# A change to a kernel

A Trainium2 kernel in Tile. Each change is traced through the code before it is run; then its result is given, and at the end why.

## The inputs

From the reference program:

~~~python
kernel_name = 'mk_xattn_seq_d2_seqx_r4_999e5a'
~~~

The reference program's inputs, by name, type and shape:

~~~text
x: float32 [1, 2048, 256]
ctx_768: float32 [1, 1601, 192]
L0_xattn_W_proj: float32 [192, 256]
L0_xattn_b_proj: float32 [256]
L0_xattn_g_state: float32 [256]
L0_xattn_beta_state: float32 [256]
L0_xattn_g_input: float32 [256]
L0_xattn_beta_input: float32 [256]
L0_xattn_g_out: float32 [256]
L0_xattn_beta_out: float32 [256]
L0_xattn_W_u: float32 [512, 256]
L0_xattn_b_u: float32 [256]
L0_xattn_W_r: float32 [512, 256]
L0_xattn_b_r: float32 [256]
L0_xattn_W_n: float32 [512, 256]
L0_xattn_b_n: float32 [256]
L1_xattn_ln1_g: float32 [256]
L1_xattn_ln1_b: float32 [256]
L1_xattn_ln2_g: float32 [256]
L1_xattn_ln2_b: float32 [256]
L1_xattn_ln3_g: float32 [256]
L1_xattn_ln3_b: float32 [256]
L1_xattn_sa_wq: float32 [256, 256]
L1_xattn_sa_bq: float32 [256]
L1_xattn_sa_wk: float32 [256, 256]
L1_xattn_sa_bk: float32 [256]
L1_xattn_sa_wv: float32 [256, 256]
L1_xattn_sa_bv: float32 [256]
L1_xattn_sa_wo: float32 [256, 256]
L1_xattn_sa_bo: float32 [256]
L1_xattn_ca_wq: float32 [256, 256]
L1_xattn_ca_bq: float32 [256]
L1_xattn_ca_wk: float32 [256, 192]
L1_xattn_ca_bk: float32 [256]
L1_xattn_ca_wv: float32 [256, 192]
L1_xattn_ca_bv: float32 [256]
L1_xattn_ca_wo: float32 [256, 256]
L1_xattn_ca_bo: float32 [256]
L1_xattn_mlp_w1: float32 [1024, 256]
L1_xattn_mlp_b1: float32 [1024]
L1_xattn_mlp_w2: float32 [256, 1024]
L1_xattn_mlp_b2: float32 [256]
~~~

## The kernel

This version passes the check below.

~~~python
from contextlib import ExitStack
import concourse.bass as bass
import concourse.tile as tile
from concourse import mybir
from concourse._compat import with_exitstack
from concourse.masks import make_identity
F32 = mybir.dt.float32
AF = mybir.ActivationFunctionType
ALU = mybir.AluOpType
AX = mybir.AxisListType
PSUM = bass.MemoryType.PSUM
P = 128
S = 2048
D = 256
L = 1601
C = 192
CK = 96
HEADS = 16
HD = 16
HP = 32
G = 4
DP = HEADS * HP
FF = 1024
NT = S // P
QB = 512
NQB = S // QB
EPS = 1e-5
_COLS = {}
_n = 0
for _name, _w in (
    ("b_proj", 2), ("g_state", 2), ("beta_state", 2), ("g_input", 2), ("beta_input", 2), ("b_r", 2),
    ("ln1_g", 2), ("ln1_b", 2), ("ln2_g", 2), ("ln2_b", 2), ("ln3_g", 2), ("ln3_b", 2),
    ("sa_bq", 4), ("sa_bk", 4), ("ca_bq", 4), ("ca_bk", 4), ("mlp_b1", 8),
):
    _COLS[_name] = (_n, _w)
    _n += _w
NCOLS = _n
_ROWS = {}
_n = 0
for _name, _w in (
    ("b_proj", D), ("b_u", D), ("b_n", D), ("g_out", D), ("beta_out", D),
    ("sa_bv", DP), ("sa_bo", D), ("ca_bv", DP), ("ca_bo", D), ("mlp_b2", D),
):
    _ROWS[_name] = (_n, _w)
    _n += _w
NROWS = _n
def chunks(n, step):
    return [(i, min(step, n - i)) for i in range(0, n, step)]
def even_blocks(n, parts):
    out, at = [], 0
    for i in range(parts):
        w = n // parts + (i < n % parts)
        out.append((at, w))
        at += w
    return out
@with_exitstack
def xattn_kernel(
    ctx: ExitStack,
    tc: tile.TileContext,
    x, xT, ctxT, cols, rows,
    w_proj, w_u, w_r, w_n,
    sa_wq, sa_wk, sa_wv, sa_wo,
    ca_wq, ca_wk, ca_wv, ca_wo,
    mlp_w1, mlp_w2,
    out,
):
    nc = tc.nc
    const = ctx.enter_context(tc.tile_pool(name="const", bufs=1))
    small = ctx.enter_context(tc.tile_pool(name="small", bufs=2))
    w_prep = tc.alloc_tile_pool(name="w_prep", bufs=1, side="right")
    p0 = tc.alloc_tile_pool(name="p0", bufs=1, side="right")
    l0 = ExitStack()
    pa = l0.enter_context(tc.tile_pool(name="pa", bufs=1, side="right"))
    ctx_sb = pa.tile([CK, 2, L], F32, name="ctx_sb")
    w_proj_sb = pa.tile([CK, 2, D], F32, name="w_proj_sb")
    nc.sync.dma_start(w_proj_sb, w_proj.rearrange("(c p) n -> p c n", p=CK))
    for n0, nw in even_blocks(L, 4):
        nc.sync.dma_start(
            ctx_sb[:, :, n0 : n0 + nw],
            ctxT.rearrange("(c p) n -> p c n", p=CK)[:, :, n0 : n0 + nw],
        )
    cols_sb = const.tile([P, NCOLS], F32, name="cols_sb")
    nc.scalar.dma_start(cols_sb, cols)
    first_rows = _ROWS["sa_bv"][0]
    rows_sb = const.tile([P, NROWS - first_rows], F32, name="rows_sb")
    rows_of = {False: (rows_sb, first_rows)}
    ident = const.tile([P, P], F32, name="ident")
    make_identity(nc, ident)
    res = const.tile([P, NT, D], F32, name="res")
    def col(name, i):
        at, _ = _COLS[name]
        return cols_sb[:, at + i : at + i + 1]
    def row(name, p=P):
        at, w = _ROWS[name]
        t, base = rows_of[at < first_rows]
        return t[:p, at - base : at - base + w]
    def load_weights(pool, w, p, name, queue=nc.gpsimd):
        k, n = w.shape
        t = pool.tile([p, k // p, n], F32, name=name)
        queue.dma_start(t, w.rearrange("(c p) n -> p c n", p=p))
        return t
    def load_compact(pool, w, p, name, queue=nc.gpsimd):
        k, n = w.shape
        stage = w_prep.tile([p, k // p, n], F32, name="stage")
        queue.dma_start(stage, w.rearrange("(c p) n -> p c n", p=p))
        t = pool.tile([p, k // p, D], F32, name=name)
        for c in range(k // p):
            nc.gpsimd.tensor_copy(
                t[:, c, :].rearrange("p (h w) -> p h w", w=HD),
                stage[:, c, :].rearrange("p (h w) -> p h w", w=HP)[:, :, :HD],
            )
        return t
    def norm_stats(mv, src, t):
        st = small.tile([P, 6], F32, name="bn_st", bufs=4)
        nc.vector.bn_stats(st, src)
        nc.vector.bn_aggr(mv[:, t, :], st)
    def inverse_root(var, name, n=4, bufs=2, keep=None):
        keep = keep or kept
        v, y, a = (small.tile([P, n], F32, name=f"{name}_{x}", bufs=bufs) for x in "vya")
        i32 = mybir.dt.int32
        keep(nc.vector.tensor_scalar_add(v, var, EPS))
        keep(
            nc.vector.tensor_scalar(
                y.bitcast(i32), v.bitcast(i32), -0.5, float(0x5F3759DF), ALU.mult, ALU.add
            )
        )
        for _ in range(3):
            keep(nc.gpsimd.tensor_mul(a, y, y))
            keep(nc.gpsimd.tensor_mul(a, a, v))
            keep(nc.gpsimd.tensor_scalar(a, a, -0.5, 1.5, ALU.mult, ALU.add))
            keep(nc.gpsimd.tensor_mul(y, y, a))
        return y
    LC = chunks(L, P)
    l0_rows = p0.tile([P, first_rows], F32, name="l0_rows")
    rows_of[True] = (l0_rows, 0)
    routed = p0.tile([P, NT, D], F32, name="routed")
    mv_r = p0.tile([P, NT, 2], F32, name="mv_r")
    mv_x = p0.tile([P, NT, 2], F32, name="mv_x")
    pw = l0.enter_context(tc.tile_pool(name="pw", bufs=2, side="right"))
    xT_sb = pa.tile([P, 2, S], F32, name="xT_sb")
    tokT = pa.tile([P, 2, L], F32, name="tokT")
    tok = pa.tile([P, len(LC), D], F32, name="tok")
    for c in range(2):
        nc.sync.dma_start(xT_sb[:, c, :], xT[c * P : (c + 1) * P, :])
    nc.sync.dma_start(l0_rows, rows[:first_rows].partition_broadcast(P))
    for t4 in range(4):
        nc.sync.dma_start(
            res[:, t4 * 4 : (t4 + 1) * 4, :],
            x[t4 * QB : (t4 + 1) * QB, :].rearrange("(t p) d -> p t d", p=P),
        )
    w_u_sb = load_weights(p0, w_u, P, "w_u_sb", nc.sync)
    w_r_sb = load_weights(p0, w_r, P, "w_r_sb", nc.sync)
    w_n_sb = load_weights(p0, w_n, P, "w_n_sb", nc.sync)
    nc.sync.dma_start(rows_sb, rows[first_rows:].partition_broadcast(P))
    sa_wk_sb = load_compact(w_prep, sa_wk, P, "sa_wk_sb", nc.sync)
    sa_wv_sb = load_compact(w_prep, sa_wv, P, "sa_wv_sb", nc.sync)
    ca_wk_sb = load_compact(w_prep, ca_wk, CK, "ca_wk_sb", nc.sync)
    ca_wv_sb = load_compact(w_prep, ca_wv, CK, "ca_wv_sb", nc.sync)
    ps_s = l0.enter_context(tc.tile_pool(name="ps_s", bufs=1, space=PSUM))
    ps = tc.alloc_tile_pool(name="ps_tok", bufs=4, space=PSUM)
    warm = pa.tile([P, QB], F32, name="warm")
    nc.vector.memset(warm, 0.0)
    pt = ps.tile([P, QB], F32, name="tok_ps")
    for _ in range(3):
        nc.tensor.matmul(pt, warm[:, :P], warm, start=True, stop=True)
    for n0, nw in even_blocks(L, 4):
        for m in range(2):
            pt = ps.tile([P, QB], F32, name="tok_ps")
            for c in range(2):
                nc.tensor.matmul(
                    pt[:, :nw],
                    w_proj_sb[:, c, m * P : (m + 1) * P],
                    ctx_sb[:, c, n0 : n0 + nw],
                    start=(c == 0),
                    stop=(c == 1),
                )
            nc.scalar.activation(
                tokT[:, m, n0 : n0 + nw], pt[:, :nw], AF.Identity, bias=col("b_proj", m)
            )
    def l0_scores(t):
        sc = ps_s.tile([P, 4 * QB], F32, name="l0_sc")
        for n0, nw in chunks(L, QB):
            for c in range(2):
                nc.tensor.matmul(
                    sc[:, n0 : n0 + nw],
                    xT_sb[:, c, t * P : (t + 1) * P],
                    tokT[:, c, n0 : n0 + nw],
                    start=(c == 0),
                    stop=(c == 1),
                )
        nmx = small.tile([P, 1], F32, name="l0_nmx")
        nc.vector.tensor_reduce(nmx, sc[:, :L], AX.X, ALU.max, negate=True)
        nc.vector.tensor_scalar_mul(nmx, nmx, 1.0 / 16.0)
        pr = pw.tile([P, L], F32, name="l0_p")
        den = small.tile([P, 1], F32, name="l0_den")
        nc.scalar.activation(
            pr, sc[:, :L], AF.Exp, bias=nmx, scale=1.0 / 16.0, accum_out=den
        )
        rden = small.tile([P, 1], F32, name="l0_rden")
        nc.vector.reciprocal(rden, den)
        return pr, rden
    got = l0_scores(0)
    for i, (k0, kw) in enumerate(LC):
        pt = ps.tile([P, QB], F32, name="tok_ps")
        for c in range(2):
            nc.tensor.matmul(
                pt[:kw, :D],
                ctx_sb[:, c, k0 : k0 + kw],
                w_proj_sb[:, c, :],
                start=(c == 0),
                stop=(c == 1),
            )
        nc.vector.tensor_add(tok[:kw, i, :], pt[:kw, :D], row("b_proj", kw))
    ps.release()
    ps_t = l0.enter_context(tc.tile_pool(name="ps_t", bufs=3, space=PSUM))
    ps_r = l0.enter_context(tc.tile_pool(name="ps_r", bufs=1, space=PSUM))
    def l0_values(t, pr, rden):
        pT = pw.tile([P, len(LC), P], F32, name="l0_pT")
        for c0, cw in chunks(len(LC), 4):
            tp = ps_t.tile([P, 4, P], F32, name="l0_tp")
            for i in range(cw):
                k0, kw = LC[c0 + i]
                nc.tensor.transpose(tp[:kw, i, :], pr[:, k0 : k0 + kw], ident)
            full = [i for i in range(cw) if LC[c0 + i][1] == P]
            if full:
                if c0 >= 8:
                    nc.vector.tensor_copy(pT[:, c0 : c0 + len(full), :], tp[:, : len(full), :])
                else:
                    nc.scalar.copy(pT[:, c0 : c0 + len(full), :], tp[:, : len(full), :])
            for i in range(len(full), cw):
                kw = LC[c0 + i][1]
                nc.vector.tensor_copy(pT[:kw, c0 + i, :], tp[:kw, i, :])
        rp = ps_r.tile([P, D], F32, name="l0_rp")
        for i, (k0, kw) in enumerate(LC):
            nc.tensor.matmul(
                rp,
                pT[:kw, i, :],
                tok[:kw, i, :],
                start=(i == 0),
                stop=(i == len(LC) - 1),
            )
        nc.vector.tensor_scalar_mul(routed[:, t, :], rp, rden)
        norm_stats(mv_r, routed[:, t, :], t)
        norm_stats(mv_x, res[:, t, :], t)
    pend = (0, *got)
    for t in range(1, NT):
        got = l0_scores(t)
        l0_values(*pend)
        pend = (t, *got)
    l0_values(*pend)
    l0.close()
    def kept(ins):
        tc.keep_in_program_order(ins)
        return ins
    def mm(out_, lhsT, rhs, **kw):
        kept(nc.tensor.matmul(out_, lhsT, rhs, **kw))
    def transpose(out_, in_):
        kept(nc.tensor.transpose(out_, in_, ident))
    KCS = {"sa": chunks(S, P), "ca": chunks(L, P)}
    WV = HD + 1
    VW = HEADS * WV + HP - WV
    def heads(ap, w):
        return ap.rearrange("p (h w) -> p h w", w=w)
    def load_wo(pool, w, name):
        t = pool.tile([P, G // 2, D], F32, name=name)
        v = w.rearrange("(pr hf j w) n -> hf j w pr n", hf=2, j=4, w=HP)
        for hf in range(2):
            for j in range(4):
                r = j * HP + hf * HD
                nc.gpsimd.dma_start(t[r : r + HD, :, :], v[hf, j, :HD])
        return t
    ps_row = ctx.enter_context(tc.tile_pool(name="ps_row", bufs=7, space=PSUM))
    ps_av = ctx.enter_context(tc.tile_pool(name="ps_av", bufs=1, space=PSUM))
    def bank():
        return ps_row.tile([P, QB], F32, name="bank")
    sa_pool = tc.alloc_tile_pool(name="sa_pool", bufs=1)
    hT_sa = sa_pool.tile([P, 2, S], F32, name="hT_sa")
    k_sa = sa_pool.tile([P, G, S], F32, name="k_sa")
    v_sa = sa_pool.tile([P, len(KCS["sa"]), VW], F32, name="v_sa")
    kt, vt, wqs, wos = {"sa": k_sa}, {"sa": v_sa}, {}, {}
    wqs["sa"] = load_compact(sa_pool, sa_wq, P, "sa_wq_sb")
    wos["sa"] = load_wo(sa_pool, sa_wo, "sa_wo_sb")
    bias8 = sa_pool.tile([P, 4 * G - 1], F32, name="bias8")
    b0 = _COLS["sa_bq"][0]
    for hf in range(2):
        for j in range(4):
            r = (hf * 4 + j) * HD
            nc.sync.dma_start(
                bias8[r : r + HD, :], cols[j * HP : j * HP + HD, b0 + hf : b0 + hf + 4 * G - 1]
            )
    def bias_of(name, pr):
        at = _COLS[name][0] - b0 + 2 * pr
        return bias8[:, at : at + 1]
    def spread(queue, dst, src, hf):
        for j in range(4):
            r = (hf * 4 + j) * HD
            queue.dma_start(dst[j * HP : j * HP + HD], src[r : r + HD])
    one = sa_pool.tile([P, 1], F32, name="one")
    nc.gpsimd.memset(one, 1.0)
    nc.gpsimd.memset(v_sa, 1.0)
    lead = tc.alloc_tile_pool(name="lead", bufs=1)
    shs, qa_bufs = [], []
    for i in range(2):
        sh = lead.tile([P, HP], F32, name=f"sh{i}")
        nc.gpsimd.memset(sh, 0.0)
        shs.append(sh)
    for i in range(3):
        qa = lead.tile([P, QB], F32, name=f"qa{i}")
        nc.gpsimd.memset(qa, 0.0)
        qa_bufs.append(qa)
    zero = lead.tile([4, QB], F32, name="zero")
    nc.gpsimd.memset(zero, 0.0)
    ITEMS = [
        (pre, qb, g)
        for pre, qb in (
            ("sa", 0), ("sa", 1), ("ca", 0), ("sa", 2), ("ca", 1), ("sa", 3), ("ca", 2), ("ca", 3),
        )
        for g in range(G)
    ]
    START = []
    for pre, _, _ in ITEMS:
        START.append(START[-1][0] + START[-1][1] if START else 0)
        START[-1] = (START[-1], len(KCS[pre]))
    NU = START[-1][0] + START[-1][1]
    groups = [(n, i) for n in range(len(ITEMS)) for i in range(START[n][1])]
    AHEAD = START[0][1] + 4
    ORDER = (
        "m0 s21 s22 m3 m3 s11 s00 a0h m1 s02 s03 m0 m3 s01 s12 a0h s10 s32 m1 s13 s30 m2 m1 a1 "
        "s20 m2 s23 m1 m0 m2 m3 a2 s31 s33 m2 m0 a3"
    ).split()
    FURTHER = (0, 1, 2, 0)
    qas, q8s, mxps, oTs, hTs = {}, {}, {}, {}, {"sa": {}, "ca": {}}
    at = {}
    def later(u, step):
        at.setdefault(min(u, NU), []).append(step)
    def q_project(n):
        pre, qb, g = ITEMS[n]
        if g % 2 == 0:
            src = hT_sa[:, :, qb * QB : (qb + 1) * QB] if pre == "sa" else hTs["ca"][qb]
            pq = bank()
            for c in range(2):
                mm(
                    pq,
                    wqs[pre][:, c, g // 2 * P : (g // 2 + 1) * P],
                    src[:, c, :],
                    start=(c == 0),
                    stop=(c == 1),
                )
            q8s[n // 2] = lead.tile([P, QB], F32, name="q8")
            kept(
                nc.scalar.activation(
                    q8s[n // 2], pq, AF.Identity, bias=bias_of(f"{pre}_bq", g // 2)
                )
            )
        qas[n] = qa_bufs[n % 3]
        mxps[n] = lead.tile([P, 4, 4, 4], F32, name="mxp", bufs=3)
        spread(nc.sync, qas[n], q8s[n // 2], g % 2)
        nc.sync.dma_start(qas[n].rearrange("(j w) n -> w j n", w=HP)[HD], zero)
    def mx_block(n, i, j):
        pre, qb, g = ITEMS[n]
        r = slice(j * HP, (j + 1) * HP)
        full = len(KCS[pre]) // 4
        mx = bank()
        if i < 4 * full:
            kb, qt = divmod(i, 4)
            mm(
                mx,
                qas[n][r, qt * P : (qt + 1) * P],
                kt[pre][r, g, kb * QB : (kb + 1) * QB],
                start=True,
                stop=True,
            )
            kept(nc.vector.tensor_reduce(mxps[n][:, j, qt, kb : kb + 1], mx, AX.X, ALU.max))
        else:
            left = L - full * QB
            for qt in range(4):
                mm(
                    mx[:, qt * left : (qt + 1) * left],
                    qas[n][r, qt * P : (qt + 1) * P],
                    kt[pre][r, g, full * QB :],
                    start=True,
                    stop=True,
                    skip_group_check=True,
                )
            kept(
                nc.vector.tensor_reduce(
                    mxps[n][:, j, :, full],
                    mx[:, : 4 * left].rearrange("p (t k) -> p t k", t=4),
                    AX.X,
                    ALU.max,
                )
            )
    def mx_finish(n):
        sh = shs[n % 2]
        kept(
            nc.vector.tensor_reduce(
                sh[:, :16].rearrange("p (j t) -> p j t", j=4), mxps[n], AX.X, ALU.max, negate=True
            )
        )
        shT = lead.tile([P, HP], F32, name="shT", bufs=2)
        kept(nc.vector.transpose(shT, sh))
        d = tc.dram_tile([P, HP], F32, name=f"sh_dram{n}")
        nc.sync.dma_start(d, shT)
        nc.sync.dma_start(
            qas[n].rearrange("(j w) (t a x) -> w j t a x", w=HP, t=4, x=HP)[HD],
            d.rearrange("(a i j t) x -> i j t a x", a=4, i=2, j=4)[0],
        )
    def scores(u, j):
        n, ci = groups[u]
        pre, qb, g = ITEMS[n]
        k0, kw = KCS[pre][ci]
        r = slice(j * HP, (j + 1) * HP)
        sc = bank()
        mm(sc[:kw], kt[pre][r, g, k0 : k0 + kw], qas[n][r, :], start=True, stop=True)
        pt = work.tile([P, QB], F32, name=f"pt{u % 4}", bufs=4)
        kept(nc.scalar.activation(pt[:kw], sc[:kw], AF.Exp, scale=HD**-0.5))
        pts[u, j] = pt
    avs, pts, ons = {}, {}, {}
    def values(u, halves=(0, 1)):
        n, ci = groups[u]
        pre, qb, g = ITEMS[n]
        kw = KCS[pre][ci][1]
        if ci == 0 and 0 in halves:
            avs[n] = ps_av.tile([P, QB], F32, name="av")
        q = slice(halves[0] * QB // 2, (halves[-1] + 1) * QB // 2)
        for j in range(4):
            h = g * 4 + j
            mm(
                avs[n][j * HP : (j + 1) * HP, q],
                vt[pre][:kw, ci, h * WV : h * WV + HP],
                pts[u, j][:kw, q],
                start=(ci == 0 and 0 in halves),
                stop=(ci == len(KCS[pre]) - 1),
                skip_group_check=True,
            )
        if 1 in halves:
            for j in range(4):
                del pts[u, j]
            if ci == len(KCS[pre]) - 1:
                item_end(n)
            if u + 1 < NU:
                for step in at.pop(u + 1, []):
                    step()
    def item_end(n):
        pre, qb, g = ITEMS[n]
        if g == 0:
            oTs[pre, qb] = work.tile([P, G // 2, QB], F32, name="oT", bufs=1)
        avT = work.tile([P, QB // HP, HP], F32, name="avT", bufs=1)
        kept(nc.vector.transpose(avT.rearrange("p b w -> p (b w)"), avs[n]))
        rs = work.tile([P, QB // HP], F32, name="rs16")
        kept(nc.vector.reciprocal(rs, avT[:, :, HD]))
        if g % 2 == 0:
            ons[n // 2] = work.tile([P, QB // HP, 2, HD], F32, name="on")
        on = ons[n // 2]
        kept(
            nc.gpsimd.tensor_mul(
                on[:, :, g % 2, :],
                avT[:, :, :HD],
                rs.unsqueeze(2).to_broadcast([P, QB // HP, HD]),
            )
        )
        def back():
            kept(
                nc.vector.transpose(
                    oTs[pre, qb][:, g // 2, :], on.rearrange("p b h w -> p (b h w)")
                )
            )
        u = START[n][0] + START[n][1]
        if g % 2:
            later(u + 2, back)
        if g == G - 1:
            for i, step in enumerate(o_project_steps(pre, qb)):
                later(u + 4 + i, step)
            if pre == "sa":
                steps = norm_steps("ca", qb, "ln2", "ca_bo")
            else:
                steps = norm_steps("mlp", qb, "ln3", "mlp_b2")
            for i, step in enumerate(steps):
                later(u + 6 + i, step)
    def o_project_steps(pre, qb):
        oT = oTs[pre, qb]
        def step(t2):
            po = bank().rearrange("p (i d) -> p i d", i=2)
            for i in range(2):
                t = 2 * t2 + i
                for c in range(G // 2):
                    mm(
                        po[:, i, :],
                        oT[:, c, t * P : (t + 1) * P],
                        wos[pre][:, c, :],
                        start=(c == 0),
                        stop=(c == G // 2 - 1),
                    )
            r = res[:, qb * 4 + 2 * t2 : qb * 4 + 2 * t2 + 2, :]
            kept(nc.vector.tensor_add(r, po, r))
        return [lambda t2=t2: step(t2) for t2 in range(2)]
    def norm_steps(kind, qb, ln, bias):
        t0 = qb * 4
        xns = []
        got = {}
        def stats(i):
            if i == 0:
                got["mvb"] = work.tile([P, 4, 2], F32, name="mvb")
            st = small.tile([P, 6], F32, name="bn_st", bufs=4)
            kept(nc.vector.bn_stats(st, res[:, t0 + i, :]))
            kept(nc.vector.bn_aggr(got["mvb"][:, i, :], st))
        def root():
            got["rs"] = inverse_root(got["mvb"][:, :, 1], "nr")
        def normed(i):
            xn = work.tile([P, D], F32, name="xn", bufs=4)
            kept(
                nc.vector.tensor_scalar(
                    xn, res[:, t0 + i, :], got["mvb"][:, i, 0:1], got["rs"][:, i : i + 1],
                    ALU.subtract, ALU.mult,
                )
            )
            xns.append(xn)
            kept(nc.gpsimd.tensor_add(res[:, t0 + i, :], res[:, t0 + i, :], row(bias)))
        def turn(c):
            if c == 0 and kind == "mlp":
                hTs.setdefault(kind, {})[qb] = hT_sa[:, :, qb * QB : (qb + 1) * QB]
            elif c == 0:
                hTs.setdefault(kind, {})[qb] = work.tile([P, 2, QB], F32, name="hT", bufs=2)
            pt = bank()
            for i in range(4):
                transpose(pt[:, i * P : (i + 1) * P], xns[i][:, c * P : (c + 1) * P])
            kept(
                nc.scalar.activation(
                    hTs[kind][qb][:, c, :], pt, AF.Identity,
                    bias=col(f"{ln}_b", c), scale=col(f"{ln}_g", c),
                )
            )
        nothing = lambda: None
        return [
            *(lambda i=i: stats(i) for i in range(4)),
            root,
            nothing,
            *(lambda i=i: normed(i) for i in range(4)),
            *(lambda c=c: turn(c) for c in range(2)),
        ]
    taken = [0] * 4
    def ahead(j):
        k = taken[j]
        if k == NU:
            return
        n, i = groups[k]
        mx_block(n, i, j)
        taken[j] += 1
        if min(taken) > k and i == START[n][1] - 1:
            mx_finish(n)
    def lead_unit():
        for j in (2, 3, 0, 1):
            ahead(j)
    pb = tc.alloc_tile_pool(name="pb", bufs=2, side="right")
    def deviation(var, name):
        rs = small.tile([P, 4], F32, name=name)
        kept(nc.vector.tensor_scalar_add(rs, var, EPS))
        kept(nc.scalar.activation(rs, rs, AF.Sqrt))
        return rs
    def inverse(rs):
        kept(nc.vector.reciprocal(rs, rs))
        return rs
    def stats_of(mvb, i, src):
        st = small.tile([P, 6], F32, name="bn_st", bufs=4)
        kept(nc.vector.bn_stats(st, src))
        kept(nc.vector.bn_aggr(mvb[:, i, :], st))
    def shift_of(mean, rs, name):
        ms = small.tile([P, 4], F32, name=name)
        kept(nc.vector.scalar_tensor_tensor(ms, mean, -1.0, rs, ALU.mult, ALU.mult))
        return ms
    def turn_block(xns, dst, g, b, both=False):
        for c in range(2):
            pt = bank()
            for i in range(4):
                transpose(pt[:, i * P : (i + 1) * P], xns[i][:, c * P : (c + 1) * P])
            if c == 0 or not both:
                kept(
                    nc.scalar.activation(
                        dst[:, c, :], pt, AF.Identity, bias=col(b, c), scale=col(g, c)
                    )
                )
            else:
                kept(
                    nc.vector.tensor_scalar(
                        dst[:, c, :], pt, col(g, c), col(b, c), ALU.mult, ALU.add
                    )
                )
    xns, nTs, rps, us, cands, mvs, devs, hns = ({} for _ in range(8))
    def normed_in(b):
        ts = slice(4 * b, 4 * b + 4)
        rx, rr = deviation(mv_x[:, ts, 1], "rs_x"), deviation(mv_r[:, ts, 1], "rs_r")
        inverse(rx)
        sr = shift_of(mv_r[:, ts, 0], inverse(rr), "ms_r")
        xns[b] = []
        for i, t in enumerate(range(4 * b, 4 * b + 4)):
            xn = pb.tile([P, D], F32, name="xn", bufs=5)
            kept(
                nc.vector.tensor_scalar(
                    xn, res[:, t, :], mv_x[:, t, 0:1], rx[:, i : i + 1], ALU.subtract, ALU.mult
                )
            )
            xns[b].append(xn)
        for i, t in enumerate(range(4 * b, 4 * b + 4)):
            r = routed[:, t, :]
            kept(
                nc.scalar.activation(
                    r, r, AF.Identity, bias=sr[:, i : i + 1], scale=rr[:, i : i + 1]
                )
            )
            xns[b].append(r)
    def turned_in(b):
        nTs[b] = [pb.tile([P, 2, QB], F32, name=nm) for nm in ("ps_nT", "in_nT")]
        turn_block(xns[b][:4], nTs[b][0], "g_state", "beta_state", both=True)
        turn_block(xns[b][4:], nTs[b][1], "g_input", "beta_input", both=True)
    def reset(b):
        rps[b] = pb.tile([P, 2, QB], F32, name="rp_T", bufs=1)
        for m in range(2):
            pr = bank()
            for c in range(4):
                mm(
                    pr,
                    w_r_sb[:, c, m * P : (m + 1) * P],
                    nTs[b][c // 2][:, c % 2, :],
                    start=(c == 0),
                    stop=(c == 3),
                )
            r = pb.tile([P, QB], F32, name="r_sb")
            kept(nc.scalar.activation(r, pr, AF.Sigmoid, bias=col("b_r", m)))
            kept(nc.vector.tensor_mul(rps[b][:, m, :], r, nTs[b][0][:, m, :]))
    def gate(b, first, w, bias, func, name):
        outs = []
        for t2 in range(2):
            pg = bank().rearrange("p (i d) -> p i d", i=2)
            for i in range(2):
                t = 2 * t2 + i
                for c in range(4):
                    src = first if c < 2 else nTs[b][1]
                    mm(
                        pg[:, i, :],
                        src[:, c % 2, t * P : (t + 1) * P],
                        w[:, c, :],
                        start=(c == 0),
                        stop=(c == 3),
                    )
            o = pb.tile([P, 2, D], F32, name=name, bufs=3)
            kept(nc.vector.tensor_add(o, pg, row(bias).unsqueeze(1).to_broadcast([P, 2, D])))
            kept(nc.scalar.activation(o, o, func))
            outs.append(o)
        return outs
    def update(b):
        us[b] = gate(b, nTs[b][0], w_u_sb, "b_u", AF.Sigmoid, "u_sb")
    def candidate(b):
        cands[b] = gate(b, rps[b], w_n_sb, "b_n", AF.Tanh, "cand_sb")
    def blend(b):
        mvs[b] = small.tile([P, 4, 2], F32, name="mv_o")
        for t2 in range(2):
            xs = res[:, 4 * b + 2 * t2 : 4 * b + 2 * t2 + 2, :]
            cand = cands[b][t2]
            kept(nc.vector.tensor_sub(cand, cand, xs))
            kept(nc.vector.tensor_mul(cand, cand, us[b][t2]))
            kept(nc.vector.tensor_add(xs, xs, cand))
            for i in range(2):
                stats_of(mvs[b], 2 * t2 + i, xs[:, i, :])
        devs[b] = deviation(mvs[b][:, :, 1], "rs_o")
    def normed_out(b):
        rs = inverse(devs[b])
        for i in range(4):
            r = res[:, 4 * b + i, :]
            kept(
                nc.vector.scalar_tensor_tensor(
                    r, r, mvs[b][:, i, 0:1], row("g_out"), ALU.subtract, ALU.mult
                )
            )
            kept(
                nc.vector.scalar_tensor_tensor(
                    r, r, rs[:, i : i + 1], row("beta_out"), ALU.mult, ALU.add
                )
            )
        mvs[b] = small.tile([P, 4, 2], F32, name="mv_sa")
        for i in range(4):
            stats_of(mvs[b], i, res[:, 4 * b + i, :])
    def begin_sa(b):
        devs[b] = deviation(mvs[b][:, :, 1], "rs_sa")
    def normed_sa(b):
        rs = inverse(devs[b])
        ms = shift_of(mvs[b][:, :, 0], rs, "ms_sa")
        hns[b] = []
        for i in range(4):
            r = res[:, 4 * b + i, :]
            hn = pb.tile([P, D], F32, name="hn", bufs=8)
            kept(
                nc.scalar.activation(
                    hn, r, AF.Identity, bias=ms[:, i : i + 1], scale=rs[:, i : i + 1]
                )
            )
            hns[b].append(hn)
            kept(nc.gpsimd.tensor_add(r, r, row("sa_bo")))
    def turned_sa(b):
        turn_block(hns[b], hT_sa[:, :, b * QB : (b + 1) * QB], "ln1_g", "ln1_b")
    def k_block(pre, w, src, pr, n0, nw, k8):
        pk = bank()
        for c in range(2):
            mm(
                pk[:, :nw],
                w[:, c, pr * P : (pr + 1) * P],
                src[:, c, n0 : n0 + nw],
                start=(c == 0),
                stop=(c == 1),
            )
        kept(nc.scalar.activation(k8, pk[:, :nw], AF.Identity, bias=bias_of(f"{pre}_bk", pr)))
    def v_block(pre, w, src, ci):
        k0, kw = KCS[pre][ci]
        pv = bank()
        for c in range(2):
            mm(
                pv[:kw, :D],
                src[:, c, k0 : k0 + kw],
                w[:, c, :],
                start=(c == 0),
                stop=(c == 1),
            )
        kept(
            nc.vector.tensor_add(
                heads(vt[pre][:kw, ci, : HEADS * WV], WV)[:, :, :HD],
                heads(pv[:kw, :D], HD),
                heads(row(f"{pre}_bv", kw), HP)[:, :, :HD],
            )
        )
    def k_sa_block(b):
        for pr in range(G // 2):
            k8 = pb.tile([P, QB], F32, name="k8", bufs=3)
            k_block("sa", sa_wk_sb, hT_sa, pr, b * QB, QB, k8)
            for hf in range(2):
                spread(nc.sync, k_sa[:, 2 * pr + hf, b * QB : (b + 1) * QB], k8, hf)
    def v_sa_block(b):
        for ci in range(4 * b, 4 * b + 4):
            v_block("sa", sa_wv_sb, hT_sa, ci)
    for g in range(G):
        kept(nc.scalar.copy(k_sa[:, g, :], one.to_broadcast([P, S])))
    normed_in(0)
    turned_in(0)
    reset(0)
    normed_in(1)
    update(0)
    turned_in(1)
    for b in range(2):
        candidate(b)
        blend(b)
        reset(b + 1)
        normed_out(b)
        normed_in(b + 2)
        update(b + 1)
        begin_sa(b)
        turned_in(b + 2)
        normed_sa(b)
        if b > 0:
            turned_sa(b - 1)
    candidate(2)
    k_sa_block(0)
    blend(2)
    v_sa_block(0)
    reset(3)
    normed_out(2)
    q_project(0)
    update(3)
    begin_sa(2)
    turned_sa(1)
    normed_sa(2)
    candidate(3)
    k_sa_block(1)
    blend(3)
    lead_unit()
    v_sa_block(1)
    turned_sa(2)
    lead_unit()
    normed_out(3)
    begin_sa(3)
    lead_unit()
    k_sa_block(2)
    lead_unit()
    normed_sa(3)
    v_sa_block(2)
    for _ in range(5):
        lead_unit()
    turned_sa(3)
    lead_unit()
    k_sa_block(3)
    q_project(1)
    lead_unit()
    v_sa_block(3)
    lead_unit()
    pb.release()
    p0.release()
    kv_ca = tc.alloc_tile_pool(name="kv_ca", bufs=1)
    k_ca = kv_ca.tile([P, G, L], F32, name="k_ca")
    v_ca = kv_ca.tile([P, len(KCS["ca"]), VW], F32, name="v_ca")
    wqs["ca"] = load_compact(kv_ca, ca_wq, P, "ca_wq_sb")
    wos["ca"] = load_wo(kv_ca, ca_wo, "ca_wo_sb")
    kt["ca"], vt["ca"] = k_ca, v_ca
    nc.gpsimd.memset(v_ca, 1.0)
    pc = tc.alloc_tile_pool(name="pc", bufs=1, side="right")
    ctx2_sb = pc.tile([CK, 2, L], F32, name="ctx2_sb")
    for c in range(2):
        nc.sync.dma_start(ctx2_sb[:, c, :], ctxT[c * CK : (c + 1) * CK, :])
    k8s = [pc.tile([P, L], F32, name=f"k8_{pr}") for pr in range(G // 2)]
    for g in range(G):
        kept(nc.scalar.copy(k_ca[:, g, :], one.to_broadcast([P, L])))
    def k_ca_block(pr, n0, nw):
        k_block("ca", ca_wk_sb, ctx2_sb, pr, n0, nw, k8s[pr][:, n0 : n0 + nw])
        if n0 + nw == L:
            for hf in range(2):
                spread(nc.scalar, k_ca[:, 2 * pr + hf, :], k8s[pr], hf)
    pieces = [
        lambda pr=pr, n0=n0, nw=nw: k_ca_block(pr, n0, nw)
        for pr in range(G // 2)
        for n0, nw in even_blocks(L, 4)
    ] + [
        lambda ci=ci: v_block("ca", ca_wv_sb, ctx2_sb, ci) for ci in range(len(KCS["ca"]))
    ]
    for n in range(2, len(ITEMS)):
        later(START[n][0] - AHEAD - 4, lambda n=n: q_project(n))
    left = AHEAD - taken[0]
    for k in range(left):
        lead_unit()
        for step in pieces[k * len(pieces) // left : (k + 1) * len(pieces) // left]:
            step()
    for j in range(4):
        for _ in range(FURTHER[j]):
            ahead(j)
    pc.release()
    w_prep.release()
    assert taken == [AHEAD + f for f in FURTHER]
    work = ctx.enter_context(tc.tile_pool(name="work", bufs=2, side="right"))
    assert (NU - AHEAD) % 4 == 0
    for u in range(0, NU - AHEAD, 4):
        half = 0
        for w in ORDER:
            if w[0] == "s":
                scores(u + int(w[1]), int(w[2]))
            elif w[0] == "m":
                ahead(int(w[1]))
            else:
                v = u + int(w[1]) - 1
                if w.endswith("h"):
                    part, half = (half,), 1 - half
                else:
                    part = (0, 1)
                if v >= 0:
                    values(v, part)
    for u in range(NU - AHEAD, NU):
        for j in range(4):
            scores(u, j)
        values(u - 1)
    values(NU - 1)
    ends = at.pop(NU)
    assert not at
    kv_ca.release()
    w_mlp = tc.alloc_tile_pool(name="w_mlp", bufs=2)
    w1_sb = k_sa[:, 0, :].rearrange("p (c n) -> p c n", c=2)
    w2_sb = k_sa[:, 1, :].rearrange("p (c n) -> p c n", c=FF // P)
    hid_bufs = [
        k_sa[:, 2:4, :].rearrange("p g s -> p (g s)").rearrange("p (f n) -> p f n", n=QB),
        v_sa.rearrange("p c w -> p (c w)")[:, : FF // P * QB].rearrange("p (f n) -> p f n", n=QB),
    ]
    nc.gpsimd.dma_start(w1_sb, mlp_w1.rearrange("(c p) n -> p c n", p=P))
    nc.gpsimd.dma_start(w2_sb, mlp_w2.rearrange("(c p) n -> p c n", p=P))
    hids = {}
    def hidden(qb):
        hT = hTs["mlp"][qb]
        hids[qb] = hid_bufs[qb % 2]
        for f in range(FF // P):
            ph = bank()
            for c in range(2):
                mm(
                    ph,
                    w1_sb[:, c, f * P : (f + 1) * P],
                    hT[:, c, :],
                    start=(c == 0),
                    stop=(c == 1),
                )
            kept(nc.scalar.activation(hids[qb][:, f, :], ph, AF.Gelu, bias=col("mlp_b1", f)))
    def outputs(qb):
        o = w_mlp.tile([P, 4, D], F32, name="o")
        dst = out[qb * QB : (qb + 1) * QB, :].rearrange("(t p) d -> p t d", p=P)
        for i2 in range(2):
            po = bank().rearrange("p (i d) -> p i d", i=2)
            for i in range(2):
                t = 2 * i2 + i
                for f in range(FF // P):
                    mm(
                        po[:, i, :],
                        hids[qb][:, f, t * P : (t + 1) * P],
                        w2_sb[:, f, :],
                        start=(f == 0),
                        stop=(f == FF // P - 1),
                    )
            t0 = qb * 4 + 2 * i2
            two = slice(2 * i2, 2 * i2 + 2)
            kept(nc.vector.tensor_add(o[:, two, :], po, res[:, t0 : t0 + 2, :]))
            nc.sync.dma_start(dst[:, two, :], o[:, two, :])
    transposed, projected, stats, turned = ends[0], ends[1:3], ends[3:8], ends[8:]
    hidden(0)
    transposed()
    outputs(0)
    for step in projected:
        step()
    hidden(1)
    for step in stats:
        step()
    outputs(1)
    for step in turned:
        step()
    for qb in range(2, NQB):
        hidden(qb)
        outputs(qb)
    w_mlp.release()
    lead.release()
    sa_pool.release()
def kernel(**inputs):
    import numpy as np
    import concourse.bacc as bacc
    from concourse.bass_utils import run_bass_kernel_spmd
    a = {k: np.asarray(v) for k, v in inputs.items()}
    l0 = {k[len("L0_xattn_"):]: v for k, v in a.items() if k.startswith("L0_xattn_")}
    l1 = {k[len("L1_xattn_"):]: v for k, v in a.items() if k.startswith("L1_xattn_")}
    def padded(w, one=None):
        o = np.zeros((*w.shape[:-1], HEADS, HP), w.dtype)
        o[..., :HD] = w.reshape(*w.shape[:-1], HEADS, HD)
        if one is not None:
            o[..., HD] = one
        return o.reshape(*w.shape[:-1], DP)
    vec = {
        "b_proj": l0["b_proj"], "g_state": l0["g_state"], "beta_state": l0["beta_state"],
        "g_input": l0["g_input"], "beta_input": l0["beta_input"], "b_r": l0["b_r"],
        "b_u": l0["b_u"], "b_n": l0["b_n"], "g_out": l0["g_out"], "beta_out": l0["beta_out"],
        "mlp_b1": l1["mlp_b1"], "mlp_b2": l1["mlp_b2"],
    }
    for k in ("ln1_g", "ln1_b", "ln2_g", "ln2_b", "ln3_g", "ln3_b"):
        vec[k] = l1[k]
    for pre in ("sa", "ca"):
        vec[f"{pre}_bq"] = padded(l1[f"{pre}_bq"])
        vec[f"{pre}_bk"] = padded(l1[f"{pre}_bk"], 1.0)
        vec[f"{pre}_bv"] = padded(l1[f"{pre}_bv"], 1.0)
        vec[f"{pre}_bo"] = l1[f"{pre}_bo"]
    arrays = {
        "x": a["x"][0],
        "xT": a["x"][0].T,
        "ctxT": a["ctx_768"][0].T,
        "cols": np.concatenate([vec[k].reshape(w, P) for k, (_, w) in _COLS.items()], 0).T,
        "rows": np.concatenate([vec[k] for k in _ROWS], 0),
        "w_proj": l0["W_proj"], "w_u": l0["W_u"], "w_r": l0["W_r"], "w_n": l0["W_n"],
    }
    for pre in ("sa", "ca"):
        for k in ("wq", "wk", "wv"):
            arrays[f"{pre}_{k}"] = padded(l1[f"{pre}_{k}"].T)
        arrays[f"{pre}_wo"] = padded(l1[f"{pre}_wo"]).T
    arrays["mlp_w1"] = l1["mlp_w1"].T
    arrays["mlp_w2"] = l1["mlp_w2"].T
    nc = bacc.Bacc("TRN2", target_bir_lowering=False, num_devices=1)
    arrays = {f"in_{k}_dram": np.ascontiguousarray(v) for k, v in arrays.items()}
    args = [
        nc.dram_tensor(k, v.shape, mybir.dt.from_np(v.dtype), kind="ExternalInput").ap()
        for k, v in arrays.items()
    ]
    args.append(nc.dram_tensor("out_0_dram", (S, D), F32, kind="ExternalOutput").ap())
    with tile.TileContext(nc) as tc:
        xattn_kernel(tc, *args)
    r = run_bass_kernel_spmd(nc, [arrays], core_ids=[0])
    return r.results[0]["out_0_dram"].reshape(1, S, D)
~~~

## The check

Each version is built for the chip and then run in the instruction-level simulator with its race detector on. The run must end, and the outputs must be finite and agree with the reference within bounds. A version can fail by a data race, a semaphore race, a deadlock, NaN or inf, wrong values, a read of memory that it has not written, or a refusal by the build. The simulator fills memory that was never written with NaN and refuses most reads of bytes that still belong to an earlier tile. Tile gives a tile its slot at its first write; tiles of one tag take their slots in the order in which the code first writes them, while other ready work may be reordered; a deadlock over slots is found when the kernel is built. The race detector takes semaphore waits and drains, with what follows from them, as order. Queue order serves between TensorE's matmuls and transposes, except in the row-tile case below; on another engine it does not order a compute instruction's write after an earlier compute instruction's read, whatever the distance. It also counts as data races, when nothing orders them, two engines on one PSUM bank and 32-partition quadrant, reads included; two matmuls from different row tiles of one tiling mode into one bank and quadrant; and two Pool instructions in which different Q7 cores both read or both write the same 16 partitions, the cores being counted from each operand's start partition. A wait on an engine's compute instruction covers its earlier compute instructions. Most reads of SBUF or PSUM bytes last written under another tensor's name are refused, padding included.

## Change 1, to the kernel above

~~~diff
--- before.py
+++ after.py
@@ -57,8 +57,8 @@
 def xattn_kernel(
     ctx: ExitStack,
     tc: tile.TileContext,
-    x, xT, ctxT, cols, rows,
-    w_proj, w_u, w_r, w_n,
+    x, xT, ctx_in, ctxT, cols, rows,
+    w_proj, w_projT, w_u, w_r, w_n,
     sa_wq, sa_wk, sa_wv, sa_wo,
     ca_wq, ca_wk, ca_wv, ca_wo,
     mlp_w1, mlp_w2,
@@ -71,14 +71,18 @@
     p0 = tc.alloc_tile_pool(name="p0", bufs=1, side="right")
     l0 = ExitStack()
     pa = l0.enter_context(tc.tile_pool(name="pa", bufs=1, side="right"))
-    ctx_sb = pa.tile([CK, 2, L], F32, name="ctx_sb")
-    w_proj_sb = pa.tile([CK, 2, D], F32, name="w_proj_sb")
-    nc.sync.dma_start(w_proj_sb, w_proj.rearrange("(c p) n -> p c n", p=CK))
-    for n0, nw in even_blocks(L, 4):
-        nc.sync.dma_start(
-            ctx_sb[:, :, n0 : n0 + nw],
-            ctxT.rearrange("(c p) n -> p c n", p=CK)[:, :, n0 : n0 + nw],
-        )
+    wT_sb = pa.tile([P, 2, D], F32, name="wT_sb")
+    nc.sync.dma_start(wT_sb, w_projT.rearrange("(c p) n -> p c n", p=P))
+    xT_sb = pa.tile([P, 2, S], F32, name="xT_sb")
+    def load_xT(b):
+        at_b = slice(b * QB, (b + 1) * QB)
+        nc.sync.dma_start(xT_sb[:, :, at_b], xT.rearrange("(c p) n -> p c n", p=P)[:, :, at_b])
+    load_xT(0)
+    ctxA = pa.tile([P, L], F32, name="ctxA")
+    nc.sync.dma_start(ctxA, ctxT[:P])
+    ctxB = pa.tile([P, L], F32, name="ctxB")
+    for r in (0, C - P):
+        nc.sync.dma_start(ctxB[r : r + C - P], ctxT[P:])
     cols_sb = const.tile([P, NCOLS], F32, name="cols_sb")
     nc.scalar.dma_start(cols_sb, cols)
     first_rows = _ROWS["sa_bv"][0]
@@ -137,17 +141,27 @@
     mv_r = p0.tile([P, NT, 2], F32, name="mv_r")
     mv_x = p0.tile([P, NT, 2], F32, name="mv_x")
     pw = l0.enter_context(tc.tile_pool(name="pw", bufs=2, side="right"))
-    xT_sb = pa.tile([P, 2, S], F32, name="xT_sb")
-    tokT = pa.tile([P, 2, L], F32, name="tokT")
-    tok = pa.tile([P, len(LC), D], F32, name="tok")
-    for c in range(2):
-        nc.sync.dma_start(xT_sb[:, c, :], xT[c * P : (c + 1) * P, :])
-    nc.sync.dma_start(l0_rows, rows[:first_rows].partition_broadcast(P))
-    for t4 in range(4):
+    y_sb = pa.tile([P, 2, S], F32, name="y_sb")
+    ctxn = pa.tile([P, len(LC), C], F32, name="ctxn")
+    w_proj_sb = pa.tile([CK, 2, D], F32, name="w_proj_sb")
+    def load_x(t4):
         nc.sync.dma_start(
             res[:, t4 * 4 : (t4 + 1) * 4, :],
             x[t4 * QB : (t4 + 1) * QB, :].rearrange("(t p) d -> p t d", p=P),
         )
+    nc.sync.dma_start(l0_rows, rows[:first_rows].partition_broadcast(P))
+    load_x(0)
+    load_xT(1)
+    full_rows = L // P * P
+    nc.sync.dma_start(
+        ctxn[:, : L // P, :], ctx_in[:full_rows].rearrange("(i p) n -> p i n", p=P)
+    )
+    nc.sync.dma_start(ctxn[: L - full_rows, L // P, :], ctx_in[full_rows:])
+    nc.sync.dma_start(w_proj_sb, w_proj.rearrange("(c p) n -> p c n", p=CK))
+    load_xT(2)
+    load_xT(3)
+    for t4 in range(1, 4):
+        load_x(t4)
     w_u_sb = load_weights(p0, w_u, P, "w_u_sb", nc.sync)
     w_r_sb = load_weights(p0, w_r, P, "w_r_sb", nc.sync)
     w_n_sb = load_weights(p0, w_n, P, "w_n_sb", nc.sync)
@@ -163,54 +177,64 @@
     pt = ps.tile([P, QB], F32, name="tok_ps")
     for _ in range(3):
         nc.tensor.matmul(pt, warm[:, :P], warm, start=True, stop=True)
-    for n0, nw in even_blocks(L, 4):
+    def queries(b):
         for m in range(2):
             pt = ps.tile([P, QB], F32, name="tok_ps")
             for c in range(2):
                 nc.tensor.matmul(
-                    pt[:, :nw],
-                    w_proj_sb[:, c, m * P : (m + 1) * P],
-                    ctx_sb[:, c, n0 : n0 + nw],
+                    pt,
+                    wT_sb[:, c, m * P : (m + 1) * P],
+                    xT_sb[:, c, b * QB : (b + 1) * QB],
                     start=(c == 0),
                     stop=(c == 1),
                 )
-            nc.scalar.activation(
-                tokT[:, m, n0 : n0 + nw], pt[:, :nw], AF.Identity, bias=col("b_proj", m)
-            )
-    def l0_scores(t):
-        sc = ps_s.tile([P, 4 * QB], F32, name="l0_sc")
-        for n0, nw in chunks(L, QB):
-            for c in range(2):
-                nc.tensor.matmul(
-                    sc[:, n0 : n0 + nw],
-                    xT_sb[:, c, t * P : (t + 1) * P],
-                    tokT[:, c, n0 : n0 + nw],
-                    start=(c == 0),
-                    stop=(c == 1),
-                )
+            copy = nc.vector.tensor_copy if m else nc.scalar.copy
+            copy(y_sb[:, m, b * QB : (b + 1) * QB], pt)
+    LEFT = 2 * QB - (L + 1) // 2
+    KEYS = [(0, QB - LEFT), (QB - LEFT, QB), (2 * QB - LEFT, QB), (3 * QB - LEFT, L - 3 * QB + LEFT)]
+    def scores_a(t):
+        sc = ps_s.tile([P, 4 * QB], F32, name="l0_sc")[:, LEFT : LEFT + L]
+        for n0, nw in KEYS:
+            nc.tensor.matmul(
+                sc[:, n0 : n0 + nw],
+                y_sb[:, 0, t * P : (t + 1) * P],
+                ctxA[:, n0 : n0 + nw],
+                start=True,
+                stop=False,
+                skip_group_check=True,
+            )
+        return sc
+    def scores_b(t, sc):
+        for (n0, nw), hi in zip(KEYS, (0, 1, 0, 1)):
+            r = slice(hi * (C - P), (hi + 1) * (C - P))
+            nc.tensor.matmul(
+                sc[:, n0 : n0 + nw],
+                y_sb[r, 1, t * P : (t + 1) * P],
+                ctxB[r, n0 : n0 + nw],
+                start=False,
+                stop=True,
+                skip_group_check=True,
+            )
+        xb = pw.tile([P, D], F32, name="l0_xb")
+        nc.vector.tensor_mul(xb, res[:, t, :], row("b_proj"))
+        cb = small.tile([P, 1], F32, name="l0_cb")
+        nc.vector.tensor_reduce(cb, xb, AX.X, ALU.add)
         nmx = small.tile([P, 1], F32, name="l0_nmx")
-        nc.vector.tensor_reduce(nmx, sc[:, :L], AX.X, ALU.max, negate=True)
-        nc.vector.tensor_scalar_mul(nmx, nmx, 1.0 / 16.0)
+        nc.vector.tensor_reduce(nmx, sc, AX.X, ALU.max, negate=True)
+        nc.vector.tensor_sub(nmx, nmx, cb)
+        nc.vector.tensor_scalar(nmx, nmx, cb, 1.0 / 16.0, ALU.add, ALU.mult)
         pr = pw.tile([P, L], F32, name="l0_p")
         den = small.tile([P, 1], F32, name="l0_den")
         nc.scalar.activation(
-            pr, sc[:, :L], AF.Exp, bias=nmx, scale=1.0 / 16.0, accum_out=den
+            pr, sc, AF.Exp, bias=nmx, scale=1.0 / 16.0, accum_out=den
         )
         rden = small.tile([P, 1], F32, name="l0_rden")
         nc.vector.reciprocal(rden, den)
         return pr, rden
-    got = l0_scores(0)
-    for i, (k0, kw) in enumerate(LC):
-        pt = ps.tile([P, QB], F32, name="tok_ps")
-        for c in range(2):
-            nc.tensor.matmul(
-                pt[:kw, :D],
-                ctx_sb[:, c, k0 : k0 + kw],
-                w_proj_sb[:, c, :],
-                start=(c == 0),
-                stop=(c == 1),
-            )
-        nc.vector.tensor_add(tok[:kw, i, :], pt[:kw, :D], row("b_proj", kw))
+    queries(0)
+    got = scores_b(0, scores_a(0))
+    for b in range(1, NQB):
+        queries(b)
     ps.release()
     ps_t = l0.enter_context(tc.tile_pool(name="ps_t", bufs=3, space=PSUM))
     ps_r = l0.enter_context(tc.tile_pool(name="ps_r", bufs=1, space=PSUM))
@@ -230,24 +254,46 @@
             for i in range(len(full), cw):
                 kw = LC[c0 + i][1]
                 nc.vector.tensor_copy(pT[:kw, c0 + i, :], tp[:kw, i, :])
-        rp = ps_r.tile([P, D], F32, name="l0_rp")
+        rp = ps_r.tile([P, QB], F32, name="l0_rp")
         for i, (k0, kw) in enumerate(LC):
             nc.tensor.matmul(
-                rp,
+                rp[:, :C],
                 pT[:kw, i, :],
-                tok[:kw, i, :],
+                ctxn[:kw, i, :],
                 start=(i == 0),
                 stop=(i == len(LC) - 1),
             )
-        nc.vector.tensor_scalar_mul(routed[:, t, :], rp, rden)
+        un = pw.tile([P, C], F32, name="l0_un")
+        nc.vector.tensor_scalar_mul(un, rp[:, :C], rden)
+        return t, rp, un
+    def l0_turn(t, rp, un):
+        for c in range(2):
+            nc.tensor.transpose(
+                rp[:CK, D + c * P : D + (c + 1) * P], un[:, c * CK : (c + 1) * CK], ident
+            )
+        uT = pw.tile([CK, 2, P], F32, name="l0_uT")
+        nc.scalar.copy(uT, rp[:CK, D:].rearrange("p (c n) -> p c n", c=2))
+        return t, rp, uT
+    def l0_project(t, rp, uT):
+        for c in range(2):
+            nc.tensor.matmul(
+                rp[:, :D], uT[:, c, :], w_proj_sb[:, c, :], start=(c == 0), stop=(c == 1)
+            )
+        nc.vector.tensor_add(routed[:, t, :], rp[:, :D], row("b_proj"))
         norm_stats(mv_r, routed[:, t, :], t)
         norm_stats(mv_x, res[:, t, :], t)
-    pend = (0, *got)
+    pend, mean = (0, *got), None
     for t in range(1, NT):
-        got = l0_scores(t)
-        l0_values(*pend)
+        sc = scores_a(t)
+        if mean:
+            mean = l0_turn(*mean)
+        got = scores_b(t, sc)
+        if mean:
+            l0_project(*mean)
+        mean = l0_values(*pend)
         pend = (t, *got)
-    l0_values(*pend)
+    l0_project(*l0_turn(*mean))
+    l0_project(*l0_turn(*l0_values(*pend)))
     l0.close()
     def kept(ins):
         tc.keep_in_program_order(ins)
@@ -945,10 +991,13 @@
     arrays = {
         "x": a["x"][0],
         "xT": a["x"][0].T,
+        "ctx": a["ctx_768"][0],
         "ctxT": a["ctx_768"][0].T,
         "cols": np.concatenate([vec[k].reshape(w, P) for k, (_, w) in _COLS.items()], 0).T,
         "rows": np.concatenate([vec[k] for k in _ROWS], 0),
-        "w_proj": l0["W_proj"], "w_u": l0["W_u"], "w_r": l0["W_r"], "w_n": l0["W_n"],
+        "w_proj": l0["W_proj"],
+        "w_projT": np.concatenate([l0["W_proj"].T, l0["W_proj"].T[:, P:]], 1),
+        "w_u": l0["W_u"], "w_r": l0["W_r"], "w_n": l0["W_n"],
     }
     for pre in ("sa", "ca"):
         for k in ("wq", "wk", "wv"):
~~~

### Trace

1. Hunks in order.
- Signature and host arrays: `ctx_in` [1601,192] and `w_projT` [256,256] are added.
- Pool `pa`: `ctx_sb`, `tokT` and `tok` go; `wT_sb`, `ctxA`, `ctxB` come; `xT_sb` is loaded in four column blocks.
- Pool `pa`: `y_sb` [128,2,2048], `ctxn` [128,13,192], `w_proj_sb` loaded later; loads are reordered.
- `queries` (tag `tok_ps`), `scores_a`/`scores_b` (tag `l0_sc`, offset `LEFT`), new tags `l0_xb`, `l0_cb`.
- `l0_rp` grows to [128,512]; `l0_turn`, `l0_project`, tags `l0_un`, `l0_uT`; new loop order.

2. Arguments. The dict order is x, xT, ctx, ctxT, cols, rows, w_proj, w_projT, w_u, which matches the signature. `W_proj` is [192,256], so `w_projT` has columns 0..191 for channels 0..191 and columns 192..255 for channels 128..191 again.

3. Algebra. The old score is x·(ctx W + b) = (x Wᵀ)·ctx + x·b. `queries` with m=0 puts channels 0..127 of x Wᵀ on the partitions of `y_sb[:, 0]`. With m=1, partitions 0..63 and 64..127 each hold channels 128..191. `for r in (0, C - P)` loads `ctxT[128:192]` into `ctxB[0:64]` and `ctxB[64:128]`. So `y_sb[r, 1]` against `ctxB[r]` sums channels 128..191 once, for either `hi`.
Is the missing x·b a fault? It is constant along a row of scores and cancels in the softmax. `nmx` goes from −max to −max−cb, then `(nmx + cb) * 1/16` gives −max/16 up to rounding. Any rounding left in that bias is common to `pr` and `den`.
Values: Σp(ctx W + b)/den = (Σp ctx/den) W + b. `un` is the bracket, `uT[:, c]` holds channels 96c..96c+95, and `w_proj_sb` is split by `p=CK` in the same way. `tensor_add(routed, rp[:, :D], row("b_proj"))` adds b once. The formula is preserved.

4. Score banks. LEFT = 1024 − 801 = 223. KEYS = (0,289), (289,512), (801,512), (1313,288), and 1313+288 = 1601, so all keys are covered. In the 2048-column tile these are columns 223..511, 512..1023, 1024..1535, 1536..1823: banks 0, 1, 2, 3, one matmul output per bank, none crossing an edge. Byte 892 is a multiple of 4.
Can one `start=True` clear another group's bits? The Trainium skill, "PSUM — Partial Sum Buffer", states that a first matmul clears the bits only in its own bank and quadrants. Each bank gets one start in `scores_a`, and `scores_b` adds on exactly the same columns and 128 partitions. The transposes traced between them write `rp`, another bank. The reduce and the Exp read columns 223..1823 only, all written.

5. Row tiles. In `scores_b`, `hi=0` (rows 0..63) writes banks 0 and 2, and `hi=1` (rows 64..127) writes banks 1 and 3. Do two row tiles of the 64-row mode meet in a bank? `zip(KEYS, (0, 1, 0, 1))` fixes the mapping for every t, so they never do. The pair `scores_a` (128 rows) then `scores_b` (64 rows) shares a bank, but in different tiling modes, and the collision rule is for one mode. The Trainium skill, "TensorE: Matmul & The Clock Gate", states that matmuls start and end in program order, so the accumulate follows the start. `lhsT` and `rhs` both begin at partition 0 or both at 64, a legal tile position.

6. The `rp` bank, traced for tile 0. `l0_values` accumulates columns 0..191 over 13 chunks, the last with kw=65. VectorE reads them into `un`. The transposes read `un`, so they wait on that VectorE instruction; they write `rp[:96, 256:384]` and `rp[:96, 384:512]`. ScalarE copies `rp[:96, 256:512]`, all of it written; a clearing of bits by the second transpose leaves data alone. The `l0_project` matmuls read `uT`, so they follow the copy; c=0 starts, clears the bits and overwrites columns 0..255, c=1 adds. VectorE then reads 0..255. Every change of engine on this bank lies on a data dependency, and each group is closed before the next opens.

7. Slots, by hand. `l0_rp` and `l0_sc` have 1 slot; `pw` and `small` tags have 2 (`bn_st` 4).
- Before the loop: sc0, pr0, rden0.
- t=1: `scores_a(1)` needs sc0 free, which Exp(0) gives; `mean` is None; pr1; `l0_values(0)` takes rp0.
- t=2: `scores_a(2)`, `l0_turn(0)`, `scores_b(2)`. pr2 needs pr0, last read by the transposes of `l0_values(0)`; rden2 needs rden0, read there as well. `l0_project(0)` frees rp0, then `l0_values(1)` first writes rp1.
- t=8: turn(6), project(6), values(7), the same pattern.
- t=15: turn(13), project(13), values(14). Tail: turn and project of 14, then values, turn, project of 15.
Each first write comes after the last read of the slot's previous holder in program order, so no cycle forms. All 16 `routed`, `mv_r` and `mv_x` entries are written. `mean` is a three-element tuple, true even for t=0.

8. PSUM total. `ps_s` 4 + `ps_tok` 4 = 8 banks. After `ps.release()`: 4 + 3 + 1 = 8, since [128,512] fp32 is 2048 bytes, the one bank `l0_rp` was already padded to. `queries(1..3)` are traced before the release and need nothing from `ps_t`.

9. Writers before readers. `y_sb` block b is written by `queries(b)`, all traced before the loop; tile 0 needs only `queries(0)`. `ctxn[:, :12]` gets rows 0..1535 and `ctxn[:65, 12]` rows 1536..1600; the read of chunk 12 is `ctxn[:65]`. `xb` reads `res[:, t]` (`load_x(t // 4)`) and `l0_rows`, both loaded earlier in the trace, and `res` is first modified after `l0.close()`. The removed token loop carried no wait that a remaining reader used: `ctx_sb`, `tok` and `tokT` have no other reader, and cross-attention loads its own `ctx2_sb`.

10. Operands. The PSUM copies run on VectorE and ScalarE; GpSimd and DMA touch no PSUM. `tensor_add` has one PSUM input. `tensor_scalar` takes one fp32 pointer `cb` and one immediate, with all operands at partition 0. The in-place chain on `nmx` is ordered by the waits Tile generates.

11. SBUF per partition during layer 0, in bytes: `const` 24256, `w_prep` 12288, `p0` 34048, `pa` 61704 (was 59408), `pw` 26120 + 5632 = 31752, `small` a few thousand. The sum is near 166,000 against about 208 KiB, with some 40 KiB to spare.

12. Weighing. No certain fault was found: the algebra holds, slots and banks balance, and each read has its writer. The riskiest new access is the 64-row accumulate from partition 64 into banks 1 and 3 behind a 128-row matmul; `zip(KEYS, (0, 1, 0, 1))` keeps the two 64-row tiles in separate banks and program order on TensorE covers the rest. Next comes the threefold reuse of `rp`, closed by the chain through `un` and `uT`. The version is expected to pass.

Verdict before the run: it passes the check (chance of passing: 85 in 100).

### Result

The version passed the check.

## Why change 1 passed

A near version failed with a data race:

~~~text
PsumBankConflict: PSUM bank conflict (core 0): PE WRITE(l0_sc_156) and the earlier PE WRITE(l0_sc_156) both use PSUM bank 2, partitions 0-31, and nothing orders them: the earlier instruction is PE instruction #14 and engine PE is only synchronized with PE instructions through #7. PSUM collision: two Tensor Engine matmuls from different row tiles (stationary operands at SBUF partitions 0 and 64, tiling mode 64x128) write the same PSUM bank quadrant (partitions 0-127 and 0-127) without ordering. The PE array runs different row tiles of one tiling mode concurrently; on trn2 this is NRT error 1004 (PSUM_COLLISION) at 4 or more fp32 columns per matmul and silently wrong sums at 1-2 columns.
[cut]
~~~

From that version to this one:

~~~diff
--- before.py
+++ after.py
@@ -191,7 +191,9 @@
             copy = nc.vector.tensor_copy if m else nc.scalar.copy
             copy(y_sb[:, m, b * QB : (b + 1) * QB], pt)
+    LEFT = 2 * QB - (L + 1) // 2
+    KEYS = [(0, QB - LEFT), (QB - LEFT, QB), (2 * QB - LEFT, QB), (3 * QB - LEFT, L - 3 * QB + LEFT)]
     def scores_a(t):
-        sc = ps_s.tile([P, 4 * QB], F32, name="l0_sc")
-        for n0, nw in chunks(L, QB):
+        sc = ps_s.tile([P, 4 * QB], F32, name="l0_sc")[:, LEFT : LEFT + L]
+        for n0, nw in KEYS:
             nc.tensor.matmul(
                 sc[:, n0 : n0 + nw],
@@ -204,8 +206,5 @@
         return sc
     def scores_b(t, sc):
-        for n0, nw, hi in (
-            (0, QB, 0), (QB, QB, 1), (2 * QB, QB // 2, 0), (2 * QB + QB // 2, QB // 2, 1),
-            (3 * QB, L - 3 * QB, 1),
-        ):
+        for (n0, nw), hi in zip(KEYS, (0, 1, 0, 1)):
             r = slice(hi * (C - P), (hi + 1) * (C - P))
             nc.tensor.matmul(
@@ -222,5 +221,5 @@
         nc.vector.tensor_reduce(cb, xb, AX.X, ALU.add)
         nmx = small.tile([P, 1], F32, name="l0_nmx")
-        nc.vector.tensor_reduce(nmx, sc[:, :L], AX.X, ALU.max, negate=True)
+        nc.vector.tensor_reduce(nmx, sc, AX.X, ALU.max, negate=True)
         nc.vector.tensor_sub(nmx, nmx, cb)
         nc.vector.tensor_scalar(nmx, nmx, cb, 1.0 / 16.0, ALU.add, ALU.mult)
@@ -228,5 +227,5 @@
         den = small.tile([P, 1], F32, name="l0_den")
         nc.scalar.activation(
-            pr, sc[:, :L], AF.Exp, bias=nmx, scale=1.0 / 16.0, accum_out=den
+            pr, sc, AF.Exp, bias=nmx, scale=1.0 / 16.0, accum_out=den
         )
         rden = small.tile([P, 1], F32, name="l0_rden")
~~~

The easiest place to break is `scores_b`, where 64-row matmuls with stationary operands at partition 0 (`hi=0`) and at partition 64 (`hi=1`) accumulate into the score tile `l0_sc`. The deciding rule is stated in the check and the message, and the Trainium skill, "PSUM — Partial Sum Buffer", agrees: two TensorE writes from different row tiles of one tiling mode may not share a bank and quadrant unsynchronised, and queue order does not serve there.

The near version split the third block of keys in two: `(2 * QB, QB // 2, 0)` and `(2 * QB + QB // 2, QB // 2, 1)`, columns 1024..1279 and 1280..1535. Both lie in one 512-column bank of the tile, which fits the message: bank 2, operands at partitions 0 and 64, mode 64x128. The message does not name the source lines, but this is the only pair in that list sharing a bank with different `hi`, and only `scores_b` writes `l0_sc` from 64-row operands.

This version has `LEFT` = 223 and `KEYS`, giving columns 223..511, 512..1023, 1024..1535 and 1536..1823, one bank each. `zip(KEYS, (0, 1, 0, 1))` assigns one row tile per bank for every `t`. In the original kernel `l0_scores` had only 128-row matmuls. Behaviour on the chip: not run.

The trace in hindsight. Step 5 decided it: the fixed map of `hi` to banks (0 and 2 for partition 0, 1 and 3 for partition 64), resting on the columns recounted in step 4. Step 11 left `small` as an estimate, with a margin large enough not to matter. The result settles, for the simulator, that the 128-row `scores_a` followed by the 64-row `scores_b` in one bank is accepted, that the threefold reuse of `rp` is ordered, and that the slots form no cycle. The mixed-mode sharing of a bank on the chip is not run.

To carry over. When a change splits a contraction into matmuls whose operands start at different partitions (0 and 64 here), list the PSUM columns and bank of each output and check that no bank and quadrant receives two row tiles of one tiling mode without a semaphore wait or an explicit drain between them.
